# A change to a kernel

A Trainium2 kernel in raw Bass. Each change is traced through the code before it is run; then its result is given, and at the end why.

## The inputs

From the reference program:

~~~python
kernel_name = 'mk_gnn_resnorm_d4_gnn_r32_95d23c'
~~~

The reference program's inputs, by name, type and shape:

~~~text
x: float32 [3125, 128]
src: int32 [100000]
dst: int32 [100000]
L0_gnn_W1: float32 [128, 256]
L0_gnn_b1: float32 [128]
L0_gnn_g1: float32 [128]
L0_gnn_be1: float32 [128]
L0_gnn_W2: float32 [128, 128]
L0_gnn_b2: float32 [128]
L0_gnn_g2: float32 [128]
L0_gnn_be2: float32 [128]
L1_gnn_W_fwd: float32 [128, 128]
L1_gnn_b_fwd: float32 [128]
L1_gnn_W_bwd: float32 [128, 128]
L1_gnn_b_bwd: float32 [128]
L2_gnn_Wi: float32 [128, 128]
L2_gnn_bi: float32 [128]
L2_gnn_A: float32 [128, 128]
L2_gnn_Wp: float32 [128, 130]
L3_gnn_Wq: float32 [128, 128]
L3_gnn_bq: float32 [128]
L3_gnn_Wk: float32 [128, 128]
L3_gnn_bk: float32 [128]
L3_gnn_Wv: float32 [128, 128]
L3_gnn_bv: float32 [128]
L3_gnn_Wo: float32 [128, 128]
L3_gnn_bo: float32 [128]
~~~

## The kernel

This version passes the check below. Parts that the changes do not touch are left out, as marked.

~~~python
import concourse.bass as bass
from concourse import mybir
from contextlib import ExitStack
P = 128
N = 3125
NB = -(-N // P)
NP = NB * P
E = 100000
GE = 512
NG = -(-E // GE)
EP = NG * GE
NT = EP // P
UE = 2 * GE
NU = EP // UE
# ... lines 15 to 20 stand in the diff
CW = 400
NC = NP // CW
BANK = 512
CHUNKS = [(c, min(BANK, NP - c)) for c in range(0, NP, BANK)]
H = 8
HD = P // H
# ... lines 27 to 33 left out
SC = 5
GNN_LAYERS = 4
# ... lines 36 to 41 stand in the diff
    ACT = mybir.ActivationFunctionType
    AX = mybir.AxisListType
    ds = bass.ds
    a_table = nc.dram_tensor("a_table", (NP, P), f32).ap()
# ... lines 46 to 59 stand in the diff
        def sem(name):
            return ctx.enter_context(nc.semaphore(name))
        at = [-(-nc.sbuf_base // 64) * 64]
        size = {f32: 4, i32: 4, bf16: 2, f16: 2}
        def sb(name, shape, dt):
            n = size[dt]
            for s in shape[1:]:
                n *= s
            t = nc.alloc_sbuf_tensor_at(name, shape, dt, offset=at[0])
            at[0] += -(-n // 64) * 64
            assert at[0] <= nc.sbuf_usable_end, (name, at[0])
            return t
# ... lines 72 to 77 left out
        identf = sb("identf", [P, P], f32)
        identb = sb("identb", [P, P], bf16)
        meanf = sb("meanf", [P, P], f32)
        onesb = sb("onesb", [P, BANK], bf16)
        zerosb = sb("zerosb", [P, BANK], bf16)
# ... lines 83 to 156 stand in the diff
        qp = sb("qp", [P, HQ, NP], bf16)
        kp = sb("kp", [P, HQ, NP], bf16)
# ... lines 159 to 162 left out
        at[0] = attn
# ... lines 164 to 171 left out
        at[0] = attn
# ... lines 173 to 176 left out
        at[0] = z_at
        pw = sb("pw", [P, 4, 2 * CW], f32)
        psum = ctx.enter_context(nc.psum_tensor("psum", [P, 8 * BANK], f32))
        def bank(j, n=BANK):
            return psum[:, j * BANK:j * BANK + n]
        done = {e: sem(f"{e}_stages") for e in ("sp", "pool", "act", "dve", "pe")}
        loaded = sem("loaded")
        step = {e: sem(f"{e}_steps") for e in ("act", "dve", "pe", "pool")}
        held = {e: sem(f"{e}_held") for e in ("act", "dve", "pe", "pool", "sp")}
        steps = dict.fromkeys(step, 0)
        passed = dict.fromkeys(done, 0)
        names = ("root_asked root_made ln_dve ln_psum ln_sq lims_ready lims_stored rows_back windows_ready "
# ... lines 189 to 195 stand in the diff
                 "one_ready deg_psum deg_taken visit_free visit_ready w2_ready agg_ready agg_sum weff_ready "
                 "hT_next s_free s_psum m_parts_ready attn_ready attn_psum wo_psum out_psum").split()
        S = {n: sem(n) for n in names}
        gathered = [sem(f"gathered{s}") for s in range(4)]
        a_staged = [sem(f"a_staged{s}") for s in range(4)]
        gat_free = [sem(f"gat_free{s}") for s in range(4)]
        a_loaded = [sem(f"a_loaded{s}") for s in range(2)]
        dst_loaded = [sem(f"dst_loaded{s}") for s in range(2)]
        dst_used = [sem(f"dst_used{s}") for s in range(2)]
        r1_stored = [sem(f"r1_stored{s}") for s in range(2)]
        r1_loaded = [sem(f"r1_loaded{s}") for s in range(2)]
        h2_psum = {n: sem(f"h2_psum{n}") for n in (3, 4)}
# ... lines 208 to 213 stand in the diff
        def after(eng, s, n):
            if not (isinstance(n, int) and n <= 0):
                eng.wait_ge(s, n)
        def hold(name, eng, s, n):
            eng.wait_ge(s, n)
            eng.sem_inc(held[name], 1)
# ... lines 220 to 228 left out
        def stepped(name, eng, i):
            steps[name] += 1
            i.then_inc(step[name], 1)
            eng.wait_ge(step[name], steps[name])
        def stage_end(name, eng, last):
            if last is None:
# ... lines 235 to 240 stand in the diff
                eng.wait_ge(done[e], passed[name])
        roots = dict(act=0, dve=0)
# ... lines 243 to 285 left out
        def _(sp):
            sp.dma_start(x[:, 0:N], ins["xT"]).then_inc(loaded, 16)
            for name in list(W) + list(V):
                sp.dma_start((W if name in W else V)[name][:, :], ins[name]).then_inc(loaded, 16)
            sp.dma_start(src_i[:, :], ins["src_cols"]).then_inc(loaded, 16)
# ... lines 291 to 306 stand in the diff
            sp.wait_ge(S["ab_taken"], 25)
# ... lines 308 to 315 stand in the diff
                    sp.dma_start(a_edges[ds(4 * i + s, 1)].rearrange("o p e -> (o p) e"),
                                 gat[:, s, :]).then_inc(a_staged[s], 16)
                    if s:
                        sp.wait_ge(a_staged[s - 1], 16 * i + 16)
# ... lines 320 to 330 stand in the diff
                    for r in range(RING):
                        hold("sp", sp, S["c_used"], steps_sp * (RING * q) + i * RING + (r + 1))
                        if transposed:
                            sp.dma_start_transpose(
                                c_ring[:, r, :],
                                c_parts[ds((i // RING) * NP, NP), ds((i % RING) * (RING * P) + r * P, P)]
                            ).then_inc(c_loaded[r], 16)
                        else:
# ... lines 339 to 363 stand in the diff
                    sp.dma_start(a_in[:, s, :], r1_edges[:, ds((2 * i + s) * UE, UE)]).then_inc(r1_loaded[s], 16)
            fetch_r1(0)
            with sp.Fori(1, NU // 2) as i:
# ... lines 367 to 377 stand in the diff
            sp.dma_start(bv_bc[:, :], ins["v_bv"].rearrange("p o -> o p").broadcast_to([P, P])).then_inc(S["bv_back"], 16)
            sp.wait_ge(S["qk_parts_ready"], 1)
# ... lines 380 to 418 left out
        def _(pool):
# ... lines 420 to 425 left out
            pool.wait_ge(loaded, 16 * len(ins))
            for m, sign in ((W["Wp"], 1), (W["WpT"], -1)):
                g.affine_select(out=m[:, :], in_=m[:, :], compare_op=ALU.is_ge, fill=0.0, base=-1,
                                pattern=[[sign, P]], channel_multiplier=-sign)
            g.memset(meanf[:, :], 1.0 / P)
# ... lines 431 to 437 stand in the diff
            g.iota(win[:, 1, :], pattern=[[1, NPAIR]], base=1, channel_multiplier=0,
                   allow_small_or_imprecise_dtypes=True)
            g.iota(iota[:, :], pattern=[[1, NP]], base=-CENTER, channel_multiplier=0,
# ... lines 441 to 470 stand in the diff
                    def add_sums(i):
                        for s in range(2):
                            first, end, before = unit(pool, 2 * i + s)
# ... lines 474 to 505 left out
        def _(act):
            a = nc.scalar
            for b in range(NB):
                act.wait_ge(S["ab_ready"], b + 1)
                o = (b % 4) * BANK
                a.activation(a_rows[:, b * P:(b + 1) * P], psum[:, o:o + P], ACT.Copy)
                last = a.activation(b_rows[:, b * P:(b + 1) * P], psum[:, o + P:o + 2 * P], ACT.Copy)
                last.then_inc(S["ab_taken"], 1)
# ... lines 514 to 546 stand in the diff
                after(act, h2_psum[3], 2 * i + s - 1)
                after(act, r1_stored[s], 16 * i)
# ... lines 549 to 559 stand in the diff
            act.wait_ge(S["w2_psum"], 1)
            a.activation(w2s[:, :], bank(6, P), ACT.Copy)
# ... lines 562 to 667 left out
        def _(dve):
            v = nc.vector
            def do(i):
                stepped("dve", dve, i)
# ... lines 672 to 684 left out
            def split_messages(whole, taken):
# ... lines 686 to 690 left out
                dve.sem_inc(S["h_parts"], NB // RING)
            dve.wait_ge(loaded, 16 * len(ins))
            do(v.memset(x[:, N:NP], 0.0))
            do(v.memset(z[:, N:NP], 0.0))
            do(v.tensor_reduce(out=vec[:, 11:12], in_=x[:, 0:N], op=ALU.add, axis=AX.X))
# ... lines 696 to 715 stand in the diff
            do(v.tensor_reduce(out=edge_w[:, 0:2], in_=win[:, 4:6, :], op=ALU.max, axis=AX.X))
            do(v.tensor_scalar(edge_w[:, 2:3], edge_w[:, 0:1], -1.0, float(NPAIR), ALU.mult, ALU.add))
# ... lines 718 to 722 left out
            def visits(tab, n, start):
                do(v.memset(rowf[:, 0, 0:n], 1.0))
                do(v.tensor_tensor(rowf[:, 1, 0:n], tab[:, 1, :], tab[:, 0, :], ALU.subtract))
                do(v.tensor_tensor_scan(rowf[:, 2, 0:n], rowf[:, 0, 0:n], rowf[:, 1, 0:n], 0.0, ALU.mult, ALU.add))
                do(v.tensor_tensor(rowf[:, 3, 0:n], rowf[:, 2, 0:n], tab[:, 1, :], ALU.subtract))
# ... lines 728 to 771 stand in the diff
            do(v.tensor_reduce(out=overrow[:, 0:1], in_=overrow[:, :], op=ALU.max, axis=AX.X))
            do(v.tensor_scalar(overrow[:, 0:1], overrow[:, 0:1], 0.0, 5.0, ALU.is_gt, ALU.mult))
            v.tensor_scalar(parts_tab[:, 0:1], overrow[:, 0:1], 5.0, None, ALU.add).then_inc(done["dve"], 1)
# ... lines 775 to 790 left out
            dve.sem_inc(S["deg_taken"], 1)
# ... lines 792 to 794 left out
            dve.sem_inc(S["deg_taken"], 1)
# ... lines 796 to 829 left out
            def pass1(i):
                for s in range(2):
                    g = 2 * i + s
                    first, end, before = unit(dve, g)
                    hold("dve", dve, dst_loaded[s], 16 * i + 16)
# ... lines 835 to 841 stand in the diff
                    if not isinstance(i, int):
# ... lines 843 to 966 left out
                    dve.sem_inc(S["pw_ready"], pairs)
# ... lines 968 to 998 left out
        def _(pe):
# ... lines 1000 to 1002 left out
            for b in range(NB):
                after(pe, S["ab_taken"], b - 3)
                o = (b % 4) * BANK
                t.matmul(psum[:, o:o + 2 * P], z[:, b * P:(b + 1) * P], W["W1"][:, :],
                         start=True, stop=True).then_inc(S["ab_ready"], 1)
# ... lines 1008 to 1043 stand in the diff
                    if messages is not None:
                        pe.wait_ge(S["h_parts"], i + (1 + messages * (2 * NB // RING)))
                    for r in range(RING):
                        pe.wait_ge(c_loaded[r], steps_pe * (16 * q) + (i * 16 + 16))
                        first = r * P if isinstance(i, int) else (i % RING) * (RING * P) + r * P
                        new = isinstance(i, int) and r == 0
                        for m in range(len(parts)):
                            weights = parts[m][:, ds(first, P)] if len(parts) > 1 else parts[m]
                            for c, w in CHUNKS:
                                last = t.matmul(psum[:, c:c + w], weights, c_ring[:, r, c:c + w],
                                                start=new and m == 0, stop=True, skip_group_check=not (new and m == 0))
                        last.then_inc(S["c_used"], 1)
                chunk(0)
                with pe.Fori(1, steps_pe) as i:
                    chunk(i)
# ... lines 1059 to 1067 left out
            def feature_rows(weights, features, ready):
                for c, w in CHUNKS:
# ... lines 1070 to 1087 stand in the diff
            pe.sem_inc(S["visit_free"], VISIT0 + 2)
            def layer1(i, s):
                first, end, before = unit(pe, 2 * i + s)
                after(pe, S["r1_made"], 2 * i + s - 1)
                pe.wait_ge(a_loaded[s], 16 * i + 16)
# ... lines 1093 to 1166 left out
                                start=True, stop=True)
# ... lines 1168 to 1174 stand in the diff
                for b in range(NB):
                    for m in range(3):
# ... lines 1177 to 1185 left out
            for k in range(GNN_LAYERS):
                node_rows(1 + k, hT, weff, P, (S["hT_next"], 2 * k))
# ... lines 1188 to 1194 stand in the diff
            stage_start("pe", pe)
            feature_rows(W["WqT"], x, S["qk_psum"])
# ... lines 1197 to 1305 left out
    arrays, ins = {}, {}
# ... lines 1307 to 1309 left out
        ins[name] = nc.dram_tensor(f"in_{name}", array.shape, _mybir.dt.from_np(array.dtype), kind="ExternalInput").ap()
# ... lines 1311 to 1314 left out
~~~

## The check

Each version is built for the chip and then run in the instruction-level simulator with its race detector on. The run must end, and the outputs must be finite and agree with the reference within bounds. A version can fail by a data race, a semaphore race, a deadlock, NaN or inf, wrong values, a read of memory that it has not written, or a refusal by the build. The simulator fills memory that was never written with NaN and refuses most reads of bytes that still belong to an earlier tile.

## Change 1, to the kernel above

~~~diff
--- before.py
+++ after.py
@@ -15,6 +15,10 @@
 PE_EDGES = 256
 NPAIR = EP // PE_EDGES
 WP = 98
+WN = 32
+NWIN = NP // WN
+SUB = NP // 4
+HALF = SUB // 2
 LAST = E - (NG - 1) * GE
 EPS = 1e-5
 CENTER = NP // 2
@@ -36,6 +40,8 @@
 PAIR0 = 512
 VISIT0 = 64
 RING = 5
+PAIRS = 4
+ROWS = 4
 def gnn(nc, ins, out):
     f32, bf16, f16, i32 = mybir.dt.float32, mybir.dt.bfloat16, mybir.dt.float16, mybir.dt.int32
     ALU = mybir.AluOpType
@@ -46,14 +52,18 @@
     a_edges = nc.dram_tensor("a_edges", (NG, P, GE), f32).ap()
     r1_edges = nc.dram_tensor("r1_edges", (P, EP), f32).ap()
     c_parts = nc.dram_tensor("c_parts", (2 * NP, NP), bf16).ap()
+    dst_half = nc.dram_tensor("dst_half", (WP, EP // WP), f16).ap()
     c_whole = nc.dram_tensor("c_whole", (NP, NP), f32).ap()
     pair_rows = nc.dram_tensor("pair_rows", (2, WP, NPAIR // WP), i32).ap()
     unit_rows = nc.dram_tensor("unit_rows", (2, WP, NU // WP), i32).ap()
-    block_rows = nc.dram_tensor("block_rows", (2, NB), i32).ap()
+    block_rows = nc.dram_tensor("block_rows", (2, NWIN), i32).ap()
     qk_parts = nc.dram_tensor("qk_parts", (6, P, NP), bf16).ap()
     head_sums = nc.dram_tensor("head_sums", (QUADS, P, NP), f32).ap()
     flag_row = nc.dram_tensor("flag_row", (P, 1), f32).ap()
     pairs_flat = pair_rows.rearrange("a p g -> a (p g)")
+    dst_flat = dst_half.rearrange("(o a) e -> o (a e)", o=1)
+    count_rows = c_parts.rearrange("n (s c) -> (n s) c", s=4)
+    whole_rows = c_whole.rearrange("n (s c) -> (n s) c", s=4)
     units_flat = unit_rows.rearrange("a p g -> a (p g)")
     ctx = ExitStack()
     with ctx:
@@ -83,74 +93,89 @@
         eps1 = sb("eps1", [P, 1], f32)
         rstd = sb("rstd", [P, NB], f32)
         iota = sb("iota", [P, NP], f16)
-        nodeid = sb("nodeid", [P, NB], f32)
+        iota_row = sb("iota_row", [P, P], f16)
+        iota_sub = sb("iota_sub", [P, SUB], f16)
+        nodeid = sb("nodeid", [P, 1], f32)
+        nodec = sb("nodec", [P, NB], f32)
+        window_at = sb("window_at", [P, NWIN], f32)
+        sel32 = sb("sel32", [P, WN], f32)
+        sel4f = sb("sel4f", [P, 4], f32)
+        sel4 = sb("sel4", [P, 4], bf16)
+        row_counts = sb("row_counts", [P, NWIN], f32)
         src_i = sb("src_i", [P, NT], i32)
         dst_i = sb("dst_i", [P, NT], i32)
-        src_c = sb("src_c", [P, NT], f32)
+        src_low = sb("src_low", [P, NT], f32)
+        row_c = sb("row_c", [P, NT], f32)
         dst_c = sb("dst_c", [P, NT], f32)
         unit_tab = sb("unit_tab", [1, 4, NU], i32)
-        block_tab = sb("block_tab", [1, 4, NB], i32)
+        block_tab = sb("block_tab", [1, 4, NWIN], i32)
         parts_tab = sb("parts_tab", [1, 8], i32)
         vec = sb("vec", [P, 32], f32)
         col_b = sb("col_b", [P, 4], bf16)
         col_f = sb("col_f", [P, 8], f32)
         row3 = sb("row3", [3, GE], bf16)
+        degs = sb("degs", [4, SUB], f32)
         base = at[0]
+        top = nc.sbuf_usable_end // 64 * 64 - 3 * NP * 4
+        def below_top():
+            assert at[0] <= top, at[0]
+        at[0] = top
+        dd = sb("dd", [P, NP], f32)
+        dsr = sb("dsr", [P, NP], f32)
+        q2 = sb("q2", [P, NP], f32)
+        at[0] = base
+        b_parts = sb("b_parts", [P, 3, NP], bf16)
+        gat = sb("gat", [P, 4, GE], f32)
+        after_gather = at[0]
         b_rows = sb("b_rows", [P, NP], f32)
         a_rows = sb("a_rows", [P, NP], f32)
+        src_high = sb("src_high", [P, NT], f32)
         edge_order = sb("edge_order", [WP, EP // WP], i32)
+        edge_half = sb("edge_half", [WP, EP // WP], f16)
         pair_lim = sb("pair_lim", [WP, 2, NPAIR // WP], i32)
         unit_lim = sb("unit_lim", [WP, 2, NU // WP], i32)
-        pair_bc = sb("pair_bc", [NB, 2, NPAIR], i32)
-        win = sb("win", [NB, 6, NPAIR], f32)
-        edge_w = sb("edge_w", [NB, 8], f32)
-        rowf = sb("rowf", [1, 5, NU], f32)
-        lim_i = sb("lim_i", [NB, 2], i32)
-        b_parts = sb("b_parts", [P, 3, NP], bf16)
-        after_b = at[0]
-        at[0] = base
-        c_hi = sb("c_hi", [P, NP], bf16)
-        c_lo = sb("c_lo", [P, NP], bf16)
-        c_sum = sb("c_sum", [P, NP], f32)
-        over = sb("over", [P, NB], f32)
-        over_out = sb("over_out", [P, NP], bf16)
+        pair_bc = sb("pair_bc", [NWIN, 2, NPAIR], i32)
+        win = sb("win", [NWIN, 6, NPAIR], f32)
+        edge_w = sb("edge_w", [NWIN, 8], f32)
+        rowf = sb("rowf", [1, 5, NWIN], f32)
+        lim_i = sb("lim_i", [NWIN, 2], i32)
+        below_top()
+        at[0] = after_gather
+        c_hi = sb("c_hi", [P, ROWS, SUB], bf16)
+        c_lo = sb("c_lo", [P, ROWS, SUB], bf16)
+        c_sum = sb("c_sum", [P, ROWS, SUB], f32)
+        over = sb("over", [P, NWIN], f32)
+        over_out = sb("over_out", [P, SUB], bf16)
         over1 = sb("over1", [P, 1], f32)
         overrow = sb("overrow", [1, P], f32)
-        gat = sb("gat", [P, 4, GE], f32)
-        gidx = sb("gidx", [P, 4, 4], i32)
-        assert at[0] <= after_b - 3 * NP * 2
-        at[0] = after_b
-        one_src = sb("one_src", [P, 2, 2, NP], bf16)
-        one_dst = sb("one_dst", [P, 2, 2, P], bf16)
-        at[0] = base
+        one_src = sb("one_src", [P, PAIRS, 2, SUB + 8], bf16)
+        one_dst = sb("one_dst", [P, PAIRS, 2, P], bf16)
+        below_top()
+        at[0] = after_gather
+        c_ring = sb("c_ring", [P, RING, NP], bf16)
+        hT = sb("hT", [P, NP], f32)
+        after_ring = at[0]
+        below_top()
+        at[0] = after_gather
         a_in = sb("a_in", [P, 2, UE], f32)
         r1 = sb("r1", [P, 2, UE], f32)
         stats = sb("stats", [P, NG, 6], f32)
         w2s = sb("w2s", [P, P], f32)
         w2t = sb("w2t", [P, P], f32)
-        shared = at[0]
-        dst_bc = sb("dst_bc", [P, 2, UE], i32)
+        dst_bc = sb("dst_bc", [P, 2, UE], f16)
         oht = sb("oht", [P, 2, UE], bf16)
-        assert at[0] <= after_b - 3 * NP * 2
-        at[0] = shared
         u = sb("u", [P, 2, UE], f32)
         ohd = sb("ohd", [P, 2, UE], f32)
         visit_sum = sb("visit_sum", [P, P], f32)
-        assert at[0] <= after_b
+        below_top()
         at[0] = base
-        c_ring = sb("c_ring", [P, RING, NP], bf16)
-        c_ring_end = at[0]
         hp = sb("hp", [P, 3, NP], bf16)
+        at[0] = after_ring
         hn = sb("hn", [P, NP], f32)
         nd = sb("nd", [P, NB, 3], f32)
         weff = sb("weff", [P, P], f32)
         wtmp = sb("wtmp", [P, 4, P], f32)
-        hT_start = at[0]
-        hT = sb("hT", [P, NP], f32)
-        assert c_ring_end <= after_b - 3 * NP * 2 and hT_start >= after_b
-        dd = sb("dd", [P, NP], f32)
-        dsr = sb("dsr", [P, NP], f32)
-        q2 = sb("q2", [P, NP], f32)
+        below_top()
         at[0] = base
         selh = sb("selh", [H, P], f32)
         bv_bc = sb("bv_bc", [P, P], f32)
@@ -189,7 +214,7 @@
                  "windows_stored windows_back ab_taken a_stored over1_ready over_stored over_back h1_psum bv_back "
                  "qk_parts_ready qk_stored mask_used m_rows_ready m_rows_stored sums_back out_sb "
                  "out_stored consts_ready row_sb r1_made bn2_ready agg_added agg_taken vaug_ready mask_ready "
-                 "pw_ready ab_ready slot_free c_made c_stored chunk_free lo_made over_ready halves_psum halves_taken "
+                 "pw_ready ab_ready slot_free evicted lo_made deg_used degs_taken half_stored over_ready halves_psum halves_taken "
                  "bn1_ready w2_psum agg_done agg_psum node_psum node_taken nd_psum nd_sb gcn_sum gcn_relu "
                  "weff_sum weff_abs hT_psum hT_ready asym_psum asym_taken delta_ready tanh_ready bq_ready qk_psum "
                  "qk_scaled m_rows_psum ex_ready pw_free o_stored o_ready pv_taken sc_psum h_parts x_ready "
@@ -208,6 +233,7 @@
         h2_taken = {n: sem(f"h2_taken{n}") for n in (3, 4)}
         packed = sem("packed")
         mask_loaded = [sem(f"mask_loaded{r}") for r in range(RING)]
+        c_stored = [sem(f"c_stored{r}") for r in range(ROWS)]
         full_loaded = [sem(f"full_loaded{r}") for r in range(3)]
         c_loaded = [sem(f"c_loaded{s}") for s in range(RING)]
         S["c_used"] = sem("c_used")
@@ -235,6 +261,9 @@
                 eng.sem_inc(done[name], 1)
             else:
                 last.then_inc(done[name], 1)
+        def stage_skip(name, eng):
+            eng.sem_inc(done[name], 1)
+            passed[name] += 1
         def stage_start(name, eng):
             passed[name] += 1
             for e in done:
@@ -291,16 +320,17 @@
             sp.dma_start(dst_i[:, :], ins["dst_cols"]).then_inc(loaded, 16)
             sp.dma_start(edge_order[:, :], ins["dst_rows"].rearrange("a (p e) -> (a p) e", p=WP)).then_inc(loaded, 16)
             sp.wait_ge(S["lims_ready"], 1)
+            sp.dma_start(dst_half, edge_half[:, :]).then_inc(S["half_stored"], 16)
             for a in range(2):
                 sp.dma_start(pair_rows[a], pair_lim[:, a, :]).then_inc(S["lims_stored"], 16)
                 sp.dma_start(unit_rows[a], unit_lim[:, a, :]).then_inc(S["lims_stored"], 16)
             sp.wait_ge(S["lims_stored"], 64)
             for a in range(2):
                 sp.dma_start(pair_bc[:, a, :],
-                             pairs_flat[a:a + 1, :].broadcast_to([NB, NPAIR])).then_inc(S["rows_back"], 16)
+                             pairs_flat[a:a + 1, :].broadcast_to([NWIN, NPAIR])).then_inc(S["rows_back"], 16)
                 sp.dma_start(unit_tab[:, a, :], units_flat[a:a + 1, :]).then_inc(S["rows_back"], 16)
             sp.wait_ge(S["windows_ready"], 1)
-            with nc.allow_non_contiguous_dma(reason="two columns of 25 numbers"):
+            with nc.allow_non_contiguous_dma(reason="two columns of 100 numbers"):
                 sp.dma_start(block_rows.rearrange("a b -> b a"), lim_i[:, :]).then_inc(S["windows_stored"], 16)
             sp.wait_ge(S["windows_stored"], 16)
             sp.dma_start(block_tab[:, 0:2, :], block_rows.rearrange("(o a) b -> o a b", o=1)).then_inc(S["windows_back"], 16)
@@ -308,8 +338,11 @@
             sp.dma_start(a_table.rearrange("(b p) f -> p b f", p=P),
                          a_rows[:, :].rearrange("p (b f) -> p b f", f=P)).then_inc(S["a_stored"], 16)
             sp.wait_ge(S["a_stored"], 16)
+            sp.wait_ge(S["half_stored"], 16)
             stage_end("sp", sp, None)
             stage_start("sp", sp)
+            for _ in range(2):
+                stage_skip("sp", sp)
             with sp.Fori(0, NG // 4) as i:
                 for s in range(4):
                     sp.wait_ge(gathered[s], 64 * i + 64)
@@ -320,11 +353,6 @@
                         sp.sem_inc(gat_free[s - 1], 1)
                 sp.wait_ge(a_staged[3], 16 * i + 16)
                 sp.sem_inc(gat_free[3], 1)
-            sp.wait_ge(S["over1_ready"], 1)
-            with nc.allow_non_contiguous_dma(reason="a column of 128 numbers"):
-                sp.dma_start(flag_row, over1[:, :]).then_inc(S["over_stored"], 16)
-            sp.wait_ge(S["over_stored"], 16)
-            sp.dma_start(overrow[:, :], flag_row.rearrange("p o -> o p")).then_inc(S["over_back"], 16)
             stage_end("sp", sp, None)
             def load_counts(q, transposed):
                 with sp.Fori(0, steps_sp) as i:
@@ -339,25 +367,6 @@
                             sp.dma_start(c_ring[:, r, :], c_parts[ds(i * (RING * P) + r * P, P), :]
                                          ).then_inc(c_loaded[r], 16)
             stage_start("sp", sp)
-            steps_sp = sp.value_load(parts_tab[0:1, 0:1], min_val=RING, max_val=2 * RING)
-            load_counts(0, False)
-            load_counts(1, True)
-            load_counts(2, False)
-            stage_end("sp", sp, None)
-            stage_start("sp", sp)
-            def fetch(i):
-                for s in range(2):
-                    after(sp, S["h1_psum"], 2 * i + s - 1)
-                    sp.dma_start(a_in[:, s, :].rearrange("p (o e) -> p o e", o=2),
-                                 a_edges[ds(4 * i + 2 * s, 2)].rearrange("o p e -> p o e")).then_inc(a_loaded[s], 16)
-                    after(sp, dst_used[s], i)
-                    sp.dma_start(dst_bc[:, s, :], ins["dst_rows"][:, ds((2 * i + s) * UE, UE)].broadcast_to([P, UE])
-                                 ).then_inc(dst_loaded[s], 16)
-            fetch(0)
-            with sp.Fori(1, NU // 2) as i:
-                fetch(i)
-            stage_end("sp", sp, None)
-            stage_start("sp", sp)
             def fetch_r1(i):
                 for s in range(2):
                     after(sp, h2_psum[4], 2 * i + s - 1)
@@ -367,11 +376,12 @@
                 fetch_r1(i)
             stage_end("sp", sp, None)
             stage_start("sp", sp)
-            load_counts(3, True)
-            load_counts(4, False)
+            steps_sp = sp.value_load(parts_tab[0:1, 0:1], min_val=RING, max_val=2 * RING)
+            load_counts(1, True)
+            load_counts(2, False)
             stage_end("sp", sp, None)
             stage_start("sp", sp)
-            for q in range(5, 5 + GNN_LAYERS):
+            for q in range(3, 3 + GNN_LAYERS):
                 load_counts(q, True)
             stage_end("sp", sp, None)
             stage_start("sp", sp)
@@ -431,7 +441,15 @@
             g.memset(onesb[:, :], 1.0)
             g.memset(zerosb[:, :], 0.0)
             g.memset(eps1[:, :], EPS)
-            g.iota(nodeid[:, :], pattern=[[P, NB]], base=0, channel_multiplier=1,
+            g.iota(nodeid[:, :], pattern=[[P, 1]], base=0, channel_multiplier=1,
+                   allow_small_or_imprecise_dtypes=True)
+            g.iota(nodec[:, :], pattern=[[P, NB]], base=-CENTER, channel_multiplier=1,
+                   allow_small_or_imprecise_dtypes=True)
+            g.iota(window_at[:, :], pattern=[[-P, NWIN]], base=0, channel_multiplier=0,
+                   allow_small_or_imprecise_dtypes=True)
+            g.iota(iota_row[:, :], pattern=[[1, P]], base=0, channel_multiplier=0,
+                   allow_small_or_imprecise_dtypes=True)
+            g.iota(iota_sub[:, :], pattern=[[1, SUB]], base=0, channel_multiplier=0,
                    allow_small_or_imprecise_dtypes=True)
             g.iota(win[:, 0, :], pattern=[[-1, NPAIR]], base=NPAIR, channel_multiplier=0,
                    allow_small_or_imprecise_dtypes=True)
@@ -441,30 +459,18 @@
                    allow_small_or_imprecise_dtypes=True).then_inc(S["consts_ready"], 1)
             stage_end("pool", pool, None)
             stage_start("pool", pool)
-            def gather(i):
-                for s in range(4):
-                    after(pool, gat_free[s], i)
-                    g.tensor_copy(gidx[:, s, :], src_i[:, ds(16 * i + 4 * s, 4)]).then_inc(S["row_sb"], 1)
-                    hold("pool", pool, S["row_sb"], 4 * i + s + 1)
-                    for k in range(4):
-                        g.indirect_dma_start(gat[:, s, k * P:(k + 1) * P], None, a_table,
-                                             bass.IndirectOffsetOnAxis(ap=gidx[:, s, k:k + 1], axis=0)
-                                             ).then_inc(gathered[s], 16)
-            gather(0)
-            with pool.Fori(1, NG // 4) as i:
-                gather(i)
+            for _ in range(2):
+                stage_skip("pool", pool)
+            for n in range(NG):
+                after(pool, gat_free[n % 4], n // 4)
+                for k in range(GE // P):
+                    tile = n * (GE // P) + k
+                    g.indirect_dma_start(gat[:, n % 4, k * P:(k + 1) * P], None, a_table,
+                                         bass.IndirectOffsetOnAxis(ap=src_i[:, tile:tile + 1], axis=0)
+                                         ).then_inc(gathered[n % 4], 16)
             stage_end("pool", pool, None)
-            for n in range(2, 7):
+            for n in range(4, 7):
                 stage_start("pool", pool)
-                if n == 3:
-                    def keep_r1(i):
-                        for s in range(2):
-                            hold("pool", pool, S["r1_made"], 2 * i + s + 1)
-                            pool.dma_start(r1_edges[:, ds((2 * i + s) * UE, UE)], r1[:, s, :]).then_inc(r1_stored[s], 16)
-                    with pool.Fori(0, NU // 2) as i:
-                        keep_r1(i)
-                    for s in range(2):
-                        pool.wait_ge(r1_stored[s], 16 * (NU // 2))
                 if n == 4:
                     pool.wait_ge(S["bn2_ready"], 1)
                     pool.sem_inc(S["agg_added"], VISIT0)
@@ -514,33 +520,83 @@
             act.wait_ge(S["ab_taken"], NB)
             stage_end("act", act, None)
             stage_start("act", act)
-            with act.Fori(0, NB) as b:
-                before = act.value_load(block_tab[0:1, 2, ds(b, 1)], min_val=PAIR0 - NPAIR, max_val=PAIR0 + NB * NPAIR)
-                end = act.value_load(block_tab[0:1, 1, ds(b, 1)], min_val=1, max_val=NPAIR)
-                act.wait_ge(S["slot_free"], (before + end) * 2 + 4)
-                for j in range(NC):
-                    a.activation(c_sum[:, j * CW:(j + 1) * CW], bank(j, CW), ACT.Copy).then_inc(S["chunk_free"], 1)
-                act.wait_ge(S["chunk_free"], 8 * b + 8)
-                act.dma_start(c_whole[ds(b * P, P), :], c_sum[:, :]).then_inc(S["c_stored"], 16)
-                a.activation(c_hi[:, :], c_sum[:, :], ACT.Copy).then_inc(S["c_made"], 1)
-                act.wait_ge(S["c_made"], b + 1)
-                act.dma_start(c_parts[ds(b * P, P), :], c_hi[:, :]).then_inc(S["c_stored"], 16)
-                act.wait_ge(S["lo_made"], b + 1)
-                act.dma_start(c_parts[ds(b * P + NP, P), :], c_lo[:, :]).then_inc(S["c_stored"], 16)
-                a.activation(over_out[:, :], c_lo[:, :], ACT.Square, accum_out=over[:, ds(b, 1)]
+            def evict(i, q):
+                w = 4 * i + q
+                before = act.value_load(block_tab[0:1, 2, ds(w, 1)], min_val=PAIR0 - NPAIR, max_val=PAIR0 + NWIN * NPAIR)
+                end = act.value_load(block_tab[0:1, 1, ds(w, 1)], min_val=1, max_val=NPAIR)
+                act.wait_ge(S["slot_free"], before + end + PAIRS)
+                after(act, c_stored[q], i * 48)
+                after(act, S["deg_used"], w + (1 - ROWS))
+                o = 2 * (q % 2) * BANK
+                both = psum[:, o:o + 2 * BANK].rearrange("p (h c) -> p h c", h=2)[:, :, 0:HALF]
+                a.activation(row_counts[:, ds(w, 1)], psum[:, o + BANK + HALF:o + BANK + HALF + 1], ACT.Copy)
+                a.activation(c_hi[:, q, :].rearrange("p (h c) -> p h c", h=2), both, ACT.Copy)
+                a.activation(c_sum[:, q, :].rearrange("p (h c) -> p h c", h=2), both, ACT.Copy
+                             ).then_inc(S["evicted"], 1)
+                hold("act", act, S["evicted"], w + 1)
+                act.dma_start(whole_rows[ds(w * P, P), :], c_sum[:, q, :]).then_inc(c_stored[q], 16)
+                act.dma_start(count_rows[ds(w * P, P), :], c_hi[:, q, :]).then_inc(c_stored[q], 16)
+            def store_low(w, q):
+                hold("act", act, S["lo_made"], w + 1)
+                act.dma_start(count_rows[ds(w * P + 4 * NP, P), :], c_lo[:, q, :]).then_inc(c_stored[q], 16)
+                after(act, S["over_ready"], w)
+                a.activation(over_out[:, :], c_lo[:, q, :], ACT.Square, accum_out=over[:, ds(w, 1)]
                              ).then_inc(S["over_ready"], 1)
-                act.wait_ge(S["over_ready"], b + 1)
-                act.wait_ge(S["c_stored"], 48 * b + 48)
+            def evict_four(i):
+                for q in range(4):
+                    evict(i, q)
+                    if not (isinstance(i, int) and q < 2):
+                        store_low(4 * i + (q - 2), (q - 2) % 4)
+            evict_four(0)
+            with act.Fori(1, NWIN // 4) as i:
+                evict_four(i)
+            for w in (NWIN - 2, NWIN - 1):
+                store_low(w, w % 4)
+            act.wait_ge(S["deg_used"], NWIN)
+            for half in range(2):
+                last = a.activation(degs[:, half * HALF:(half + 1) * HALF], bank(6 + half, HALF)[0:4, :], ACT.Copy)
+            last.then_inc(S["degs_taken"], 1)
+            act.wait_ge(S["over1_ready"], 1)
+            with nc.allow_non_contiguous_dma(reason="a column of 128 numbers"):
+                act.dma_start(flag_row, over1[:, :]).then_inc(S["over_stored"], 16)
+            act.wait_ge(S["over_stored"], 16)
+            act.dma_start(overrow[:, :], flag_row.rearrange("p o -> o p")).then_inc(S["over_back"], 16)
+            for q in range(ROWS):
+                act.wait_ge(c_stored[q], 48 * (NWIN // ROWS))
+            act.wait_ge(S["degs_taken"], 1)
             stage_end("act", act, None)
             stage_start("act", act)
+            steps_act = act.value_load(parts_tab[0:1, 0:1], min_val=RING, max_val=2 * RING)
+            def load_rows(i):
+                for r in range(RING):
+                    if isinstance(i, int):
+                        act.wait_ge(S["c_used"], i * RING + r + 1)
+                    else:
+                        hold("act", act, S["c_used"], i * RING + (r + 1))
+                    act.dma_start(c_ring[:, r, :], c_parts[ds(i * (RING * P) + r * P, P), :]).then_inc(c_loaded[r], 16)
+            load_rows(0)
             for k, half in enumerate((y, z)):
                 act.wait_ge(S["halves_psum"], k + 1)
                 a.activation(half[:, :], psum[:, 0:NP], ACT.Copy).then_inc(S["halves_taken"], 1)
+            load_rows(1)
             root_act(act, dsr[:, :], dsr[:, :], 0.0)
             root_act(act, q2[:, :], q2[:, :], 0.0)
             root_act(act, dd[:, :], dd[:, :], 0.0)
+            with act.Fori(2, steps_act) as i:
+                load_rows(i)
             stage_end("act", act, None)
             stage_start("act", act)
+            def fetch(i, s):
+                after(act, S["h1_psum"], 2 * i + (s - 1))
+                for n in (2 * s, 2 * s + 1):
+                    act.wait_ge(a_staged[n], 16 * i + 16)
+                act.dma_start(a_in[:, s, :].rearrange("p (o e) -> p o e", o=2),
+                              a_edges[ds(4 * i + 2 * s, 2)].rearrange("o p e -> p o e")).then_inc(a_loaded[s], 16)
+                after(act, dst_used[s], i)
+                act.dma_start(dst_bc[:, s, :], dst_flat[:, ds((2 * i + s) * UE, UE)].broadcast_to([P, UE])
+                              ).then_inc(dst_loaded[s], 16)
+            for s in range(2):
+                fetch(0, s)
             root_act(act, vec[:, 3:4], vec[:, 3:4], eps1[:, 0:1])
             act.wait_ge(S["bn1_ready"], 1)
             def relu1(i, s):
@@ -549,11 +605,21 @@
                 act.wait_ge(S["h1_psum"], 2 * i + s + 1)
                 a.activation(r1[:, s, :], psum[:, s * UE:(s + 1) * UE], ACT.Relu, scale=vec[:, 4:5],
                              bias=vec[:, 5:6]).then_inc(S["r1_made"], 1)
-            relu1(0, 0)
-            relu1(0, 1)
-            with act.Fori(1, NU // 2) as i:
-                relu1(i, 0)
-                relu1(i, 1)
+            def keep_r1(i, s):
+                hold("act", act, S["r1_made"], 2 * i + s + 1)
+                act.dma_start(r1_edges[:, ds((2 * i + s) * UE, UE)], r1[:, s, :]).then_inc(r1_stored[s], 16)
+            def unit_act(i, more):
+                for s in range(2):
+                    relu1(i, s)
+                    if more:
+                        fetch(i + 1, s)
+                    keep_r1(i, s)
+            unit_act(0, True)
+            with act.Fori(1, NU // 2 - 1) as i:
+                unit_act(i, True)
+            unit_act(NU // 2 - 1, False)
+            for s in range(2):
+                act.wait_ge(r1_stored[s], 16 * (NU // 2))
             stage_end("act", act, None)
             stage_start("act", act)
             root_act(act, vec[:, 3:4], vec[:, 3:4], eps1[:, 0:1])
@@ -696,20 +762,29 @@
             do(v.tensor_scalar(vec[:, 11:12], vec[:, 11:12], 1.0 / N, None, ALU.mult))
             do(v.tensor_scalar(z[:, 0:N], x[:, 0:N], vec[:, 11:12], None, ALU.subtract))
             dve.sem_inc(S["x_ready"], 1)
-            v.tensor_scalar(src_c[:, :], src_i[:, :], float(-CENTER), None, ALU.add)
-            v.tensor_scalar(dst_c[:, :], dst_i[:, :], float(-CENTER), None, ALU.add)
             for k, op in enumerate((ALU.min, ALU.max)):
                 do(v.tensor_reduce(out=pair_lim[:, k, :], in_=edge_order[:, :].rearrange("p (g e) -> p g e", e=PE_EDGES),
                                    op=op, axis=AX.X))
-                do(v.tensor_single_scalar(pair_lim[:, k, :], pair_lim[:, k, :], 7, op=ALU.arith_shift_right))
+                do(v.tensor_single_scalar(pair_lim[:, k, :], pair_lim[:, k, :], 5, op=ALU.arith_shift_right))
                 do(v.tensor_reduce(out=unit_lim[:, k, :], in_=pair_lim[:, k, :].rearrange(
                     "p (g e) -> p g e", e=UE // PE_EDGES),
                                    op=op, axis=AX.X))
+                do(v.tensor_single_scalar(unit_lim[:, k, :], unit_lim[:, k, :], 2, op=ALU.arith_shift_right))
+            do(v.tensor_scalar(edge_half[:, :], edge_order[:, :], float(-CENTER), None, ALU.add))
             dve.sem_inc(S["lims_ready"], 1)
+            v.tensor_scalar(dst_c[:, :], dst_i[:, :], float(-CENTER), None, ALU.add)
+            do(v.tensor_scalar(src_high[:, :], src_i[:, :], float(SUB), None, ALU.is_ge))
+            for k in (2, 3):
+                do(v.scalar_tensor_tensor(src_high[:, :], src_i[:, :], float(k * SUB), src_high[:, :], ALU.is_ge, ALU.add))
+            do(v.scalar_tensor_tensor(src_low[:, :], src_high[:, :], float(-SUB), src_i[:, :], ALU.mult, ALU.add))
+            do(v.scalar_tensor_tensor(row_c[:, :], dst_i[:, :], 4.0, src_high[:, :], ALU.mult, ALU.add))
             dve.wait_ge(S["rows_back"], 64)
             dve.wait_ge(S["consts_ready"], 1)
-            do(v.tensor_scalar(win[:, 2, :], pair_bc[:, 0, :], nodeid[0:NB, 0:1], None, ALU.is_le))
-            do(v.tensor_scalar(win[:, 3, :], pair_bc[:, 1, :], nodeid[0:NB, 0:1], None, ALU.is_ge))
+            do(v.tensor_reduce(out=sel32[:, :], in_=identf[:, :].rearrange("p (d s) -> p d s", s=4), op=ALU.add, axis=AX.X))
+            do(v.tensor_reduce(out=sel4f[:, :], in_=identf[:, :].rearrange("p (d s) -> p s d", s=4), op=ALU.add, axis=AX.X))
+            do(v.tensor_copy(sel4[:, :], sel4f[:, :]))
+            do(v.tensor_scalar(win[:, 2, :], pair_bc[:, 0, :], nodeid[0:NWIN, 0:1], None, ALU.is_le))
+            do(v.tensor_scalar(win[:, 3, :], pair_bc[:, 1, :], nodeid[0:NWIN, 0:1], None, ALU.is_ge))
             do(v.tensor_tensor(win[:, 2, :], win[:, 2, :], win[:, 3, :], ALU.mult))
             do(v.tensor_tensor(win[:, 4, :], win[:, 2, :], win[:, 0, :], ALU.mult))
             do(v.tensor_tensor(win[:, 5, :], win[:, 2, :], win[:, 1, :], ALU.mult))
@@ -728,44 +803,49 @@
                 do(v.tensor_scalar(tab[:, 2, :], rowf[:, 3, 0:n], float(start), None, ALU.add))
             do(v.tensor_scalar(unit_tab[:, 1, :], unit_tab[:, 1, :], 1.0, None, ALU.add))
             visits(unit_tab, NU, VISIT0)
-            do(v.scalar_tensor_tensor(rowf[:, 4, :], unit_tab[:, 2, :], 32.0, unit_tab[:, 1, :], ALU.mult, ALU.add))
-            do(v.scalar_tensor_tensor(unit_tab[:, 3, :], rowf[:, 4, :], 32.0, unit_tab[:, 0, :], ALU.mult, ALU.add))
+            do(v.scalar_tensor_tensor(rowf[:, 4, 0:NU], unit_tab[:, 2, :], 32.0, unit_tab[:, 1, :], ALU.mult, ALU.add))
+            do(v.scalar_tensor_tensor(unit_tab[:, 3, :], rowf[:, 4, 0:NU], 32.0, unit_tab[:, 0, :], ALU.mult, ALU.add))
             dve.wait_ge(S["windows_back"], 16)
-            visits(block_tab, NB, PAIR0)
+            visits(block_tab, NWIN, PAIR0)
             dve.wait_ge(S["ab_taken"], NB)
             split(b_parts, b_rows)
             stage_end("dve", dve, None)
             stage_start("dve", dve)
-            dve.sem_inc(S["one_ready"], 2 * PAIR0)
-            def one_hots(b, p, before):
-                slot = (before + p) & 1
+            do(v.memset(one_src[:, :, :, SUB:SUB + 1], 1.0))
+            dve.sem_inc(S["one_ready"], PAIR0)
+            def one_hots(w, p, before):
+                slot = (before + p) & (PAIRS - 1)
+                dve.wait_ge(S["slot_free"], before + p + 1)
                 for t in range(2):
-                    dve.wait_ge(S["slot_free"], (before + p) * 2 + t + 1)
-                    v.tensor_scalar(one_src[:, ds(slot, 1), t, :].rearrange("p o n -> p (o n)"), iota[:, :],
-                                    src_c[:, ds(p * 2 + t, 1)], None, ALU.is_equal)
-                    v.tensor_scalar(one_dst[:, ds(slot, 1), t, :].rearrange("p o n -> p (o n)"),
-                                    iota[:, ds(b * P, P)], dst_c[:, ds(p * 2 + t, 1)], None,
-                                    ALU.is_equal).then_inc(S["one_ready"], 1)
-            def window(eng, b):
-                first = eng.value_load(block_tab[0:1, 0, ds(b, 1)], min_val=0, max_val=NPAIR - 2)
-                end = eng.value_load(block_tab[0:1, 1, ds(b, 1)], min_val=2, max_val=NPAIR)
-                before = eng.value_load(block_tab[0:1, 2, ds(b, 1)], min_val=PAIR0 - NPAIR, max_val=PAIR0 + NB * NPAIR)
+                    v.tensor_scalar(one_src[:, ds(slot, 1), t, 0:SUB].rearrange("p o n -> p (o n)"), iota_sub[:, :],
+                                    src_low[:, ds(p * 2 + t, 1)], None, ALU.is_equal)
+                    last = v.tensor_scalar(one_dst[:, ds(slot, 1), t, :].rearrange("p o n -> p (o n)"), iota_row[:, :],
+                                           row_c[:, ds(p * 2 + t, 1)], window_at[:, ds(w, 1)],
+                                           ALU.subtract, ALU.is_equal)
+                last.then_inc(S["one_ready"], 1)
+            def window(eng, w):
+                first = eng.value_load(block_tab[0:1, 0, ds(w, 1)], min_val=0, max_val=NPAIR - 2)
+                end = eng.value_load(block_tab[0:1, 1, ds(w, 1)], min_val=2, max_val=NPAIR)
+                before = eng.value_load(block_tab[0:1, 2, ds(w, 1)], min_val=PAIR0 - NPAIR, max_val=PAIR0 + NWIN * NPAIR)
                 return first, end, before
-            def rest_of_counts(b):
-                dve.wait_ge(S["c_made"], b + 1)
-                v.tensor_tensor(c_lo[:, :], c_sum[:, :], c_hi[:, :], ALU.subtract).then_inc(S["lo_made"], 1)
-            def count_block(b):
-                first, end, before = window(dve, b)
-                one_hots(b, first, before)
-                if not isinstance(b, int):
-                    rest_of_counts(b + -1)
-                with dve.Fori(first + 1, end) as p:
-                    one_hots(b, p, before)
-            count_block(0)
-            with dve.Fori(1, NB) as b:
-                count_block(b)
-            rest_of_counts(NB - 1)
-            dve.wait_ge(S["over_ready"], NB)
+            def low_counts(w, q):
+                dve.wait_ge(S["evicted"], w + 1)
+                v.tensor_tensor(c_lo[:, q, :], c_sum[:, q, :], c_hi[:, q, :], ALU.subtract).then_inc(S["lo_made"], 1)
+            def count_four(i):
+                for q in range(4):
+                    w = 4 * i + q
+                    first, end, before = window(dve, w)
+                    one_hots(w, first, before)
+                    if not (isinstance(i, int) and q < 2):
+                        low_counts(4 * i + (q - 2), (q - 2) % 4)
+                    with dve.Fori(first + 1, end) as p:
+                        one_hots(w, p, before)
+            count_four(0)
+            with dve.Fori(1, NWIN // 4) as i:
+                count_four(i)
+            for w in (NWIN - 2, NWIN - 1):
+                low_counts(w, w % 4)
+            dve.wait_ge(S["over_ready"], NWIN)
             do(v.tensor_reduce(out=over1[:, :], in_=over[:, :], op=ALU.max, axis=AX.X))
             dve.sem_inc(S["over1_ready"], 1)
             dve.wait_ge(S["over_back"], 16)
@@ -835,7 +915,7 @@
                     with dve.Fori(first, end) as b:
                         dve.wait_ge(S["visit_free"], before + b + 1)
                         v.tensor_scalar(oht[:, ds((before + b) & 1, 1), :].rearrange("p o e -> p (o e)"),
-                                        dst_bc[:, s, :], nodeid[:, ds(b, 1)], None,
+                                        dst_bc[:, s, :], nodec[:, ds(b, 1)], None,
                                         ALU.is_equal).then_inc(S["visit_ready"], 1)
                     after(dve, dst_used[s], i)
                     v.memset(vec[:, 30 + s:31 + s], 0.0).then_inc(dst_used[s], 1)
@@ -1008,36 +1088,47 @@
             pe.wait_ge(S["consts_ready"], 1)
             stage_end("pe", pe, None)
             stage_start("pe", pe)
-            pe.sem_inc(S["slot_free"], 2 * PAIR0 + 4)
-            def window_pe(b):
-                first = pe.value_load(block_tab[0:1, 0, ds(b, 1)], min_val=0, max_val=NPAIR - 2)
-                end = pe.value_load(block_tab[0:1, 1, ds(b, 1)], min_val=2, max_val=NPAIR)
-                before = pe.value_load(block_tab[0:1, 2, ds(b, 1)], min_val=PAIR0 - NPAIR, max_val=PAIR0 + NB * NPAIR)
+            pe.sem_inc(S["slot_free"], PAIR0 + PAIRS)
+            for half in range(2):
+                t.matmul(bank(6 + half, HALF)[0:4, :], zerosb[:, 0:4], zerosb[:, 0:HALF], start=True, stop=True)
+            def window_pe(w):
+                first = pe.value_load(block_tab[0:1, 0, ds(w, 1)], min_val=0, max_val=NPAIR - 2)
+                end = pe.value_load(block_tab[0:1, 1, ds(w, 1)], min_val=2, max_val=NPAIR)
+                before = pe.value_load(block_tab[0:1, 2, ds(w, 1)], min_val=PAIR0 - NPAIR, max_val=PAIR0 + NWIN * NPAIR)
                 return first, end, before
-            def count_tile(slot, s, j, start):
-                return t.matmul(bank(j, CW), one_dst[:, ds(slot, 1), s, :].rearrange("p o n -> p (o n)"),
-                                one_src[:, ds(slot, 1), s, j * CW:(j + 1) * CW].rearrange("p o n -> p (o n)"),
-                                start=start, stop=True, skip_group_check=True)
-            def count_pe(b):
-                first, end, before = window_pe(b)
-                slot = (before + first) & 1
-                pe.wait_ge(S["one_ready"], (before + first) * 2 + 2)
-                for j in range(NC):
-                    if not isinstance(b, int):
-                        pe.wait_ge(S["chunk_free"], 8 * (b + -1) + j + 1)
-                    for s in range(2):
-                        last = count_tile(slot, s, j, s == 0)
-                last.then_inc(S["slot_free"], 2)
-                with pe.Fori(first + 1, end) as p:
-                    slot = (before + p) & 1
-                    for s in range(2):
-                        pe.wait_ge(S["one_ready"], (before + p) * 2 + s + 1)
-                        for j in range(NC):
-                            last = count_tile(slot, s, j, False)
-                        last.then_inc(S["slot_free"], 1)
-            count_pe(0)
-            with pe.Fori(1, NB) as b:
-                count_pe(b)
+            def count_pair(k, p, before, new):
+                slot = (before + p) & (PAIRS - 1)
+                pe.wait_ge(S["one_ready"], before + p + 1)
+                for s in range(2):
+                    for half, n in ((0, HALF), (1, HALF + 1)):
+                        last = t.matmul(bank(2 * k + half, n), one_dst[:, ds(slot, 1), s, :].rearrange("p o n -> p (o n)"),
+                                        one_src[:, ds(slot, 1), s, half * HALF:half * HALF + n
+                                                ].rearrange("p o n -> p (o n)"),
+                                        start=new and s == 0, stop=True, skip_group_check=True)
+                last.then_inc(S["slot_free"], 1)
+            def source_degrees(w, q):
+                pe.wait_ge(S["lo_made"], w + 1)
+                for part in (c_hi, c_lo):
+                    for half in range(2):
+                        last = t.matmul(bank(6 + half, HALF)[0:4, :], sel4[:, :],
+                                        part[:, q, half * HALF:(half + 1) * HALF],
+                                        start=False, stop=True, skip_group_check=True)
+                last.then_inc(S["deg_used"], 1)
+            def count_four_pe(i):
+                for q in range(4):
+                    w = 4 * i + q
+                    first, end, before = window_pe(w)
+                    after(pe, S["evicted"], w + -1)
+                    count_pair(q % 2, first, before, True)
+                    if not (isinstance(i, int) and q < 2):
+                        source_degrees(4 * i + (q - 2), (q - 2) % 4)
+                    with pe.Fori(first + 1, end) as p:
+                        count_pair(q % 2, p, before, False)
+            count_four_pe(0)
+            with pe.Fori(1, NWIN // 4) as i:
+                count_four_pe(i)
+            for w in (NWIN - 2, NWIN - 1):
+                source_degrees(w, w % 4)
             stage_end("pe", pe, None)
             def aggregate(q, parts, messages=None):
                 def chunk(i):
@@ -1070,18 +1161,25 @@
                     last = t.matmul(psum[:, c:c + w], weights[:, :], features[:, c:c + w], start=True, stop=True)
                 last.then_inc(ready, 1)
             stage_start("pe", pe)
+            pe.sem_inc(S["c_used"], RING)
             for k in range(2):
                 after(pe, S["halves_taken"], k)
                 feature_rows(W["W1"][:, k * P:(k + 1) * P], z, S["halves_psum"])
             pe.wait_ge(S["halves_taken"], 2)
             steps_pe = pe.value_load(parts_tab[0:1, 0:1], min_val=RING, max_val=2 * RING)
-            pe.sem_inc(S["c_used"], RING)
-            for q in range(2):
-                after(pe, S["deg_taken"], q)
-                aggregate(q, [onesb[:, 0:P]])
-                pe.drain().then_inc(S["deg_psum"], 1)
+            ends = sorted({c for c, _ in CHUNKS} | {k * SUB for k in range(4)}) + [NP]
+            for c, e in zip(ends, ends[1:]):
+                k = c // SUB
+                last = t.matmul(psum[:, c:e], identf[0:4, k:k + 1].broadcast_to([4, P]),
+                                degs[:, c - k * SUB:e - k * SUB], start=True, stop=True)
+            last.then_inc(S["deg_psum"], 1)
+            pe.wait_ge(S["deg_taken"], 1)
+            for w in range(NWIN):
+                last = t.matmul(psum[:, w * WN:(w + 1) * WN], row_counts[:, w:w + 1].broadcast_to([P, P]), sel32[:, :],
+                                start=True, stop=True)
+            last.then_inc(S["deg_psum"], 1)
             pe.wait_ge(S["deg_taken"], 2)
-            aggregate(2, [b_parts[:, m, :] for m in range(3)])
+            aggregate(0, [b_parts[:, m, :] for m in range(3)])
             pe.drain().then_inc(S["deg_psum"], 1)
             stage_end("pe", pe, None)
             stage_start("pe", pe)
@@ -1168,7 +1266,7 @@
             last.then_inc(S["nd_psum"], 1)
             node_rows(0, x, W["Wfb"], 2 * P)
             parts = [hp[:, m, :] for m in range(3)]
-            for k, q in enumerate((3, 4)):
+            for k, q in enumerate((1, 2)):
                 if not k:
                     pe.wait_ge(S["node_taken"], NB)
                 aggregate(q, parts, k)
@@ -1188,7 +1286,7 @@
                 pe.wait_ge(S["node_taken"], (2 + k) * NB)
                 feature_rows(W["WAT"], hT, S["asym_psum"])
                 pe.wait_ge(S["asym_taken"], k + 1)
-                aggregate(5 + k, parts, 2 + k)
+                aggregate(3 + k, parts, 2 + k)
                 pe.drain().then_inc(S["agg_sum"], 1)
             norm_pe(pe)
             stage_end("pe", pe, None)
~~~

### Trace

1. Hunks in order.
   - Constants: WN=32, NWIN=100, SUB=800, HALF=400, PAIRS=ROWS=4.
   - DRAM: `dst_half`, `count_rows`, `whole_rows`; `block_rows` widens to 100.
   - SBUF: new tables, `gat` beside `b_parts`, `dd/dsr/q2` at the top, four-deep `c_hi/c_lo/c_sum` and `one_src/one_dst`.
   - Semaphores: `evicted`, `deg_used`, `degs_taken`, `half_stored`, a `c_stored` list.
   - `stage_skip` on sp and pool; static gather; act takes over count stores, row loads, `a_in` fetch and r1 stores.
   - dve, pe: 32-node windows by four source quarters; degrees from small matmuls; aggregate indices shift.

2. Stage counters. sp ends stage 0 (done 1), starts (passed 1), skips twice (done 3, passed 3), gathers, ends (done 4), starts with passed 4 and runs `fetch_r1`. Pool does the same and resumes at `range(4, 7)`. Other engines entering stages 1 to 3 need at most 3, and stage 4 needs 4, so the gather overlaps stages 1–3 by design. Does anything overwrite its buffers meanwhile? `gat` lies between `b_parts` and `after_gather`; stage tiles start at `after_gather`. `hp` (19200 bytes) covers only `b_parts`. That is disjoint.

3. Gather. Tile n uses slot n%4 and waits `gat_free` ≥ n//4. sp waits `gathered[s]` ≥ 64i+64, four full DMAs, and the next four start only after the slot is freed. sp waits for `a_staged[3]`, and for `a_staged[s-1]` inside the loop, before round i+1, so act's wait `16 * i + 16` counts one complete DMA. Index columns are static slices of `src_i`, so the removed `gidx` copy is not missed.

4. Row numbering. `row_c = 4*dst + src_high`, and `src_low = src - 800*src_high`. Window w holds rows 128w to 128w+127. `one_dst` tests p − row_c == −128w: two fp32 [P,1] scalars, the shared dtype that the Trainium skill asks of two pointer scalars. `iota_sub` reaches 799, exact in f16. `count_rows` splits row n into four, so row 4n+s is (n, s); the low part starts at 4·NP rows, which is c_parts row NP. All agree.

5. Pair slots. pe seeds `slot_free` with 516. Pair k waits for 513+k, hence for k−3 finished pairs, the last being k−4, the earlier owner of slot k&3. `one_ready` starts at 512 and pe waits 513+k. The increment sits on the last of four dve writes in a FIFO queue. The ones column at 800 is set under `do` before the seed. The second half reads columns 400..800, 401 elements, all written.

6. PSUM. Window w uses banks 2(w%2) and the next; banks 6 and 7 hold source degrees. `start=new and s == 0` is given once per bank, so neither half clears the other. Degree banks are first zeroed by a `start=True` matmul over the same 400 columns, which sets the bits; later `start=False` matmuls add, as the Trainium skill's accumulation rule has it. pe reuses a bank at window w only after `evicted` ≥ w−1, meaning window w−2 was read. act evicts w at `before + end + 4` = 516 + all pairs through w. Two engines do not meet in one bank.

7. Four-row buffers. evict(w) waits `c_stored[q]` ≥ 48i (three DMAs of w−4; `store_low(w-4)` was issued after evict(w−2)) and `deg_used` ≥ w−3, the matmuls over w−4. dve writes `c_lo[q]` after `evicted` ≥ w+1, so it inherits both, and the Square of w−4 precedes on act's FIFO.

8. Can windows deadlock? Take w=6. dve builds the first pair, then waits `evicted` ≥ 5 (window 4). All of window 4's one-hots are already made, pe can finish them, and act needs only `deg_used` ≥ 1 and `lo_made` ≥ 3, both met earlier. pe then waits `lo_made` ≥ 5, which dve gives. The tail calls cover 98 and 99. It drains.

9. Windows 98 and 99 cover nodes 3136–3199, beyond N=3125. If no edge falls there, the reduction gives first=392, end=0. The loads of dve and pe declare first ≤ 390 and end ≥ 2; the lines between `edge_w[:, 2:3]` and `visits` are left out. Those unchanged bounds fit clamps there, and with first 390, end 392 the window counts zero. This stays unproved.

10. Window and unit tables. `pair_lim` is shifted by 5; units are reduced from it and shifted by 2, so blocks of 128 survive. `rowf` is 100 wide and the unit use is cut to `0:NU` = 98. `edge_half` is dst − 1600, exact in f16, stored under `lims_ready` and waited by `half_stored`. `nodec` carries the same −1600, so `oht` matches. Values hold.

11. Degrees. `sel4[p,s]` picks p%4; `degs[k]` gives sources 800k onward, and `ends` cuts at every 512 and 800, so no piece crosses a bank or a quarter. `sel32` picks p//4; output w·32 stays inside a bank. Source first, destination second, the old order. Both operands of the `degs` matmuls start at partition 0 with four rows.

12. Row loads in stage 2. `c_used` is seeded with 5 before the feature matmuls, so `load_rows(0)` passes before act takes the halves. `load_rows(1)` waits 6..10, given by chunk 0 of `aggregate(0, …)`, which needs `deg_taken` = 2. Could dve need an act root before that? Its lines there are left out; the printed `sem_inc(S["deg_taken"], 1)` lines show no root wait beside them. At q=1, sp waits 5·steps + r+1 and 5 + 5·steps is reached. Counts close.

13. Stage 3. fetch(i+1, s) waits `h1_psum` ≥ 2i+s+1, already awaited by `relu1(i, s)`, so `a_in` is free. `dst_used[s]` ≥ i+1 comes from dve's visits, consumed before that layer finishes as far as printed. `keep_r1` holds `r1_made` ≥ 2i+s+1; the next relu waits `r1_stored`. The last unit is i=48 with no fetch, and both `r1_stored` totals of 784 are awaited. No cycle shows.

14. Space. After `base` the longest chain that `below_top` checks is 27392 + 44800 + about 15.7 KB, under a top reduced by 38400 bytes. `base` depends on lines left out, so the total cannot be formed; `below_top` would refuse at build.

15. Weighing. No printed line yields a fault. The riskiest new access is the four-deep `c_hi/c_lo` reuse, closed by `after(act, S["deg_used"], w + (1 - ROWS))` with the `c_stored[q]` wait. Residual risks, in the order met: space, empty windows, act's `load_rows(1)` ahead of the roots. The forecast is a pass.

Verdict before the run: it passes the check (chance of passing: 73 in 100).

### Result

The version read memory that it had not written, or went out of bounds.

~~~text
RuntimeError: Attempt to read data for sbuf tensor hT_137 (id: 94) accessed memory that's potentially conflicting with
  - u_145 (line 78, 
~~~

## Trying a fix

The message, cut after "line 78", says that a read of `hT` touched bytes taken by `u`. Counted from `after_gather`, `hT` follows the 32000-byte `c_ring`: 32000 to 44800. The stage chain ends `oht` at 30336, so `u` takes 30336 to 38528, `ohd` runs to 46720 and `visit_sum` to 47232; all three cross `hT`. The change dropped `hT_start >= after_b` and `at[0] = shared`. `hT` is likely live beside these tiles. A repair has to keep all three off `hT`. Moving `hT` up would lengthen the longest chain that `below_top` checks by 15232 bytes. `gat` is exactly 8192 bytes and dead once sp and pool end their gather stage, so it can hold `u`; `ohd` can return over `dst_bc` and `oht`, and `visit_sum` then ends at 30848.

~~~diff
--- before.py
+++ after.py
@@ -126,4 +126,5 @@
         at[0] = base
         b_parts = sb("b_parts", [P, 3, NP], bf16)
+        gat_at = at[0]
         gat = sb("gat", [P, 4, GE], f32)
         after_gather = at[0]
@@ -163,9 +164,14 @@
         w2s = sb("w2s", [P, P], f32)
         w2t = sb("w2t", [P, P], f32)
+        shared = at[0]
         dst_bc = sb("dst_bc", [P, 2, UE], f16)
         oht = sb("oht", [P, 2, UE], bf16)
+        at[0] = gat_at
         u = sb("u", [P, 2, UE], f32)
+        assert at[0] <= after_gather
+        at[0] = shared
         ohd = sb("ohd", [P, 2, UE], f32)
         visit_sum = sb("visit_sum", [P, P], f32)
+        assert at[0] <= after_ring - NP * 4
         below_top()
         at[0] = base
~~~

With `u` in the old `gat` bytes and the others ending at 30848, nothing of the edge layers reaches `hT` at 32000. Stage 4 waits for sp and pool, hence for the whole gather, and the earlier kernel already laid `u` and `ohd` over `dst_bc` and `oht`. No chain grows. The risk is a left-out use of `u` or `ohd` before stage 4, or a second fault in the later aggregates, which this stop hid. A pass is likelier than not. Chance of passing: 77 in 100.

The patched version passed the check.

The pass confirms that separate bytes for `hT` end the refusal, and shows no second fault; the patched version was not run on a chip. It cures the fault and gives up only that `u` lies apart from `gat`, and `ohd` apart from `dst_bc` and `oht`. "all three cross `hT`" is false: `visit_sum` starts at 46720, past 44800. The role of `hT` was guessed, because the lines that use it beside `u` are left out; neither hunk was tested alone.

## Why change 1 failed

The deciding rule, that the simulator refuses most reads of bytes that belong to another tile, comes from the check and the message. The earlier kernel kept the tiles apart by two bounds taken together: `hT_start >= after_b` and, after `visit_sum`, `assert at[0] <= after_b`. The change deleted both.

On a chip the addresses would be the same, so a read of `hT` would likely return `u`'s values there (not run).

The trace in hindsight. Step 14 handled the layout as a space sum only, and step 2 closed overlap with "stage tiles start at `after_gather`" and "That is disjoint." That compares `gat` with `hp` and with the stage tiles, never the stage tiles with each other. Nothing in the trace asked whether a tile declared from `after_gather` outlives its own stage.

The diff gave the warning before the run. It removes `assert c_ring_end <= after_b - 3 * NP * 2 and hT_start >= after_b`, a line that checks that `hT` starts past the layer tiles, and `below_top()` bounds only the upper end.

Step 15's "No printed line yields a fault" was therefore false: the printed layout lines hold the overlap. It then named the four-deep count buffers as the riskiest access, and its residual risks do not include aliasing.

Step 1 has a smaller slip: act does not take over the count stores, because the removed act lines already issue them. Step 8 has another: up to `evicted` ≥ 5, act's own waits ask for `lo_made` ≥ 2, since `store_low` of window 2 comes after the eviction of window 4. The 3 is pe's wait in `source_degrees` for window 2, which stands before the later pairs of window 4. That does not change its conclusion. Step 9 rightly stayed open; the patch does not touch it, and the patched version passed with it as it stands.

To carry over. When a re-layout of hand-placed SBUF tiles deletes an assertion that kept one tile clear of others, work out the new byte ranges of that tile and of each group restarted at the same base, and, where they overlap, whether both tiles are in use at once. A check of the upper limit does not replace the deleted one.
